# A change to a kernel

A Trainium2 kernel in Tile for eight cores. Each change is traced through the code before it is run; then its result is given, and at the end why.

## The inputs

From the reference program:

~~~python
kernel_name = 'mk_conv_preact_d2_conv_nhwc768_r4_8c146f'
_drawn_inputs = setup_float32
def setup_float32(seed: int=0):
    np.random.seed(seed)
    _w = jnp.asarray
    def _rec_inputs():
        import jax
        import jax.numpy as jnp
        _gk = jax.random.key(0)
        x = -0.0001538 + 1 * jax.random.normal(jax.random.fold_in(_gk, 1), (8, 32, 32, 192), jnp.float32)
        return x
    x = _rec_inputs()
    def _L0_conv_setup():
        import jax, jax.numpy as jnp
        import numpy as np
        DIM = 192
        NUM_HEADS = 12
        key = jax.random.key(0)
        k1, k2, k3 = jax.random.split(key, 3)
        x = jax.random.normal(k1, (8, 32, 32, DIM), dtype=jnp.float32)
        lim_qkv = float(np.sqrt(6.0 / (DIM + 3 * DIM)))
        lim_o = float(np.sqrt(6.0 / (DIM + DIM)))
        w_qkv = jax.random.uniform(k2, (DIM, 3 * DIM), jnp.float32, -lim_qkv, lim_qkv)
        w_o = jax.random.uniform(k3, (DIM, DIM), jnp.float32, -lim_o, lim_o)
        return {'x': x, 'w_qkv': w_qkv, 'w_o': w_o}
    _L0_conv_all = _L0_conv_setup()
    _L0_conv_in = {k: v for k, v in _L0_conv_all.items() if k in ('w_qkv', 'w_o')}
    del _L0_conv_all
    def _L1_conv_setup():
        import jax, jax.numpy as jnp
        import numpy as np
        DIM = 192
        NUM_BLOCKS = 4
        BLOCK = DIM // NUM_BLOCKS
        SCALE = 0.02
        def _block_mul(t, w):
            return jnp.einsum('...bd,bdk->...bk', t, w)
        key = jax.random.key(0)
        ks = jax.random.split(key, 7)
        x = jax.random.normal(ks[0], (8, 16, 16, DIM), dtype=jnp.float32)
        w1 = SCALE * jax.random.normal(ks[1], (2, NUM_BLOCKS, BLOCK, BLOCK), dtype=jnp.float32)
        b1 = SCALE * jax.random.normal(ks[2], (2, NUM_BLOCKS, BLOCK), dtype=jnp.float32)
        w2 = SCALE * jax.random.normal(ks[3], (2, NUM_BLOCKS, BLOCK, BLOCK), dtype=jnp.float32)
        b2 = SCALE * jax.random.normal(ks[4], (2, NUM_BLOCKS, BLOCK), dtype=jnp.float32)
        lim = 1.0 / np.sqrt(DIM)
        bias_w = jax.random.uniform(ks[5], (DIM, DIM), minval=-lim, maxval=lim, dtype=jnp.float32)
        bias_b = jax.random.uniform(ks[6], (DIM,), minval=-lim, maxval=lim, dtype=jnp.float32)
        return {'x': x, 'w1': w1, 'b1': b1, 'w2': w2, 'b2': b2, 'bias_w': bias_w, 'bias_b': bias_b}
    _L1_conv_all = _L1_conv_setup()
    _L1_conv_in = {k: v for k, v in _L1_conv_all.items() if k in ('w1', 'b1', 'w2', 'b2', 'bias_w', 'bias_b')}
    del _L1_conv_all
    return {'x': x, 'L0_conv_w_qkv': _L0_conv_in['w_qkv'], 'L0_conv_w_o': _L0_conv_in['w_o'], 'L1_conv_w1': _L1_conv_in['w1'], 'L1_conv_b1': _L1_conv_in['b1'], 'L1_conv_w2': _L1_conv_in['w2'], 'L1_conv_b2': _L1_conv_in['b2'], 'L1_conv_bias_w': _L1_conv_in['bias_w'], 'L1_conv_bias_b': _L1_conv_in['bias_b']}
def setup_float32(seed=0):
    import zlib
    import numpy as np
    out = dict(_drawn_inputs(seed))
    spreads = {}
    factors = {'L1_conv_w1': 3.392, 'L1_conv_b1': 8.0, 'L1_conv_w2': 2.739}
    for name, (base, spread) in spreads.items():
        noise = np.random.default_rng([zlib.crc32(name.encode()), seed]).standard_normal(out[name].shape)
        drawn = base * np.exp(spread * noise) if base else spread * noise
        out[name] = jnp.asarray(drawn.astype(out[name].dtype))
    for name, factor in factors.items():
        out[name] = (out[name] * factor).astype(out[name].dtype)
    return out
def setup_inputs():
    return {k: jnp.asarray(v).astype(jnp.bfloat16) for k, v in setup_float32(0).items()}
~~~

## The kernel

This version passes the check below.

~~~python
from collections import deque
import contextlib
import ml_dtypes
import numpy as np
import concourse.bass as bass
import concourse.tile as tile
from concourse import mybir
from concourse.libnrt import PhysicalAddress, get_dma_mask_from_physical, logical_to_physical_core_id
BF = mybir.dt.bfloat16
F32 = mybir.dt.float32
U32 = mybir.dt.uint32
ACT = mybir.ActivationFunctionType
ALU = mybir.AluOpType
RG = [list(range(8))]
PIECES = [(0, 0, 0, 64), (0, 0, 64, 128), (0, 1, 0, 128), (1, 0, 0, 128), (1, 1, 0, 64), (1, 1, 64, 128)]
SAFE = 240.0
def input_shard_spec():
    return {"x": (("core_a", "core_b", "hbm"), None, None, None)}
def _consts():
    p = np.arange(128)[:, None]
    a = np.arange(4)[None, :]
    tok = p * 4 + a
    h, w = tok // 32, tok % 32
    ke = np.arange(272)
    kh = np.concatenate([2 * (ke // 17), 2 * (ke // 17) + 1])
    kw = np.concatenate([ke % 17, ke % 17])
    th = 2 * np.pi * ((h[:, :, None] * kh + w[:, :, None] * kw) % 32) / 32.0
    fwd = np.concatenate([np.cos(th), -np.sin(th)], axis=2) / 32.0
    c = np.where((kw == 0) | (kw == 16), 1.0, 2.0) / 32.0
    thi = th.transpose(2, 1, 0).reshape(544, 512)
    ire = c[:, None] * np.cos(thi)
    iim = -c[:, None] * np.sin(thi)
    inv = np.zeros((128, 10, 512))
    for par in range(2):
        o = 272 * par
        for j in range(2):
            inv[:, 4 * par + j] = ire[o + j * 128:o + (j + 1) * 128]
            inv[:, 4 * par + 2 + j] = iim[o + j * 128:o + (j + 1) * 128]
        inv[64 * par:64 * par + 16, 8 + par] = ire[o + 256:o + 272]
        inv[64 * par + 32:64 * par + 48, 8 + par] = iim[o + 256:o + 272]
    bf = ml_dtypes.bfloat16
    g = np.kron(np.eye(16), np.ones((6, 6)) / 6144.0).astype(np.float32)
    blk = np.zeros((128, 6), np.float32)
    blk[:, 0:4] = np.kron(np.eye(4), np.ones((32, 1)))
    blk[0, 4] = blk[32, 4] = blk[64, 5] = blk[96, 5] = 1 / 6144.0
    return fwd.astype(bf), inv.astype(bf), g, blk
def kernel(tc, ins, outs):
    nc = tc.nc
    x = ins["x"]
    out = outs[0]
    fwd_np, inv_np, g_np, blk_np = _consts()
    fwd_d = nc.inline_tensor(fwd_np, name="c_fwd")
    inv_d = nc.inline_tensor(inv_np, name="c_inv")
    g_d = nc.inline_tensor(g_np, name="c_g")
    blk_d = nc.inline_tensor(blk_np, name="c_blk")
    V, S, P, T = nc.vector, nc.scalar, nc.gpsimd, nc.tensor
    W, NCH = 256, 4
    with contextlib.ExitStack() as es:
        es.enter_context(tc.manual_schedule(engines={mybir.EngineType.PE, mybir.EngineType.SP}))
        cst = es.enter_context(tc.sbuf_pool(name="cst", bufs=1))
        ppool = es.enter_context(tc.sbuf_pool(name="pp", bufs=8))
        wk = es.enter_context(tc.sbuf_pool(name="wk", bufs=2))
        dq = es.enter_context(tc.tile_pool(name="dq", bufs=1, space=bass.MemoryType.DRAM))
        xs = cst.tile([128, 2, 2, 2, 192], BF, name="xs")
        xv = x[:, :, :, :].flatten().rearrange("(s p a c) -> p s a c", s=2, p=128, a=4)
        for h, eng in ((0, nc.sync), (1, nc.scalar)):
            eng.dma_start(out=xs[:, h].rearrange("p s a c -> p s (a c)"), in_=xv[:, :, 2 * h:2 * h + 2].rearrange("p s a c -> p s (a c)"))
        def of_u(t, u):
            return t[:, u // 4, u % 2, (u // 2) % 2, :]
        warm = cst.tile([128, 512], BF, name="warm")
        V.memset(warm[:].bitcast(U32), 0)
        ident = cst.tile([128, 128], BF, name="ident")
        P.memset(ident[:], 1.0)
        P.affine_select(ident[:], ident[:], pattern=[[-1, 128]], compare_op=ALU.is_equal, fill=0.0, base=0, channel_multiplier=1)
        wqkv = cst.tile([96, 2, 576], BF, name="wqkv")
        nc.scalar.dma_start(out=wqkv[:], in_=ins["L0_conv_w_qkv"][:, :].rearrange("(a p) n -> p a n", p=96))
        blk = cst.tile([128, 6], F32, name="blk")
        nc.sync.dma_start(out=blk[:], in_=blk_d[:, :])
        gm = cst.tile([96, 96], F32, name="gm")
        nc.sync.dma_start(out=gm[:], in_=g_d[:, :])
        wo = cst.tile([96, 2, 192], BF, name="wo")
        nc.sync.dma_start(out=wo[:], in_=ins["L0_conv_w_o"][:, :].rearrange("(a p) n -> p a n", p=96))
        bw = cst.tile([96, 2, 192], BF, name="bw")
        nc.sync.dma_start(out=bw[:], in_=ins["L1_conv_bias_w"][:, :].rearrange("(a p) n -> p a n", p=96))
        w1bd = cst.tile([96, 2, 3, 96], BF, name="w1bd")
        w2bd = cst.tile([96, 2, 2, 96], BF, name="w2bd")
        wqp = cst.tile([96, 2, 12, 32], BF, name="wqp")
        wkp = cst.tile([96, 2, 12, 32], BF, name="wkp")
        V.memset(wkp[:].bitcast(U32), 0)
        V.memset(wqp[:].bitcast(U32), 0)
        ones = cst.tile([128, 32], BF, name="ones")
        V.memset(ones[:], 1.0)
        P.memset(w1bd[:].bitcast(U32), 0)
        P.memset(w2bd[:].bitcast(U32), 0)
        for hf in range(2):
            for b in range(2):
                sl = slice(48 * b, 48 * b + 48)
                nc.sync.dma_start(out=w1bd[sl, hf, 0:2, sl], in_=ins["L1_conv_w1"][:, 2 * hf + b, :, :].rearrange("r d k -> d r k"))
                nc.sync.dma_start(out=w2bd[sl, hf, :, sl], in_=ins["L1_conv_w2"][:, 2 * hf + b, :, :].rearrange("r d k -> d r k"))
        b1 = cst.tile([96, 2, 2], BF, name="b1")
        b2c = cst.tile([96, 2, 2], BF, name="b2c")
        for hf in range(2):
            nc.sync.dma_start(out=b1[:, :, hf:hf + 1], in_=ins["L1_conv_b1"][:, 2 * hf:2 * hf + 2, :].rearrange("r b k -> (b k) r").unsqueeze(2))
            nc.sync.dma_start(out=b2c[:, :, hf:hf + 1], in_=ins["L1_conv_b2"][:, 2 * hf:2 * hf + 2, :].rearrange("r b k -> (b k) r").unsqueeze(2))
        brow = cst.tile([97, 2, 2, 96], BF, name="brow")
        nc.sync.dma_start(out=brow[96:97, :, :, :], in_=ins["L1_conv_b2"][:, :, :].rearrange("r (h b) k -> h r (b k)", h=2).unsqueeze(0))
        bbrow = cst.tile([97, 192], BF, name="bbrow")
        nc.sync.dma_start(out=bbrow[96:97, :], in_=ins["L1_conv_bias_b"][:].unsqueeze(0))
        fwd = cst.tile([128, 4, 1088], BF, name="fwd")
        inv = cst.tile([128, 10, 512], BF, name="inv")
        for t in range(0, 4, 2):
            nc.sync.dma_start(out=fwd[:, t:t + 2, :], in_=fwd_d[:, t:t + 2, :])
        nc.sync.dma_start(out=inv[:], in_=inv_d[:, :, :])
        pid = nc.sync.partition_id()
        for hf in range(2):
            P.tensor_copy(wkp[:, hf, :, 0:16], wqkv[:, hf, 192:384].rearrange("p (h d) -> p h d", h=12))
        for hf in range(2):
            P.tensor_copy(wqp[:, hf, :, 0:16], wqkv[:, hf, 0:192].rearrange("p (h d) -> p h d", h=12))
        vaug = cst.tile([128, 8, 12, 17], BF, name="vaug")
        V.memset(vaug[:, :, :, 16:17], 1.0)
        mhalf = cst.tile([96, 2], F32, name="mhalf")
        P.memset(mhalf[:], -0.5)
        xT = cst.tile([96, 2, 1024], BF, name="xT")
        xn = cst.tile([96, 2, 1024], BF, name="xn")
        qT = cst.tile([128, 3, 1024], BF, name="qT")
        kT = cst.tile([128, 3, 1024], BF, name="kT")
        ats = [cst.tile([128, 2, 192], BF, name=f"at{c}") for c in range(NCH)]
        x1 = cst.tile([128, 8, 192], BF, name="x1")
        x1T = cst.tile([97, 2, 1024], BF, name="x1T")
        r1 = cst.tile([97, 2, 560], BF, name="r1")
        i1 = cst.tile([96, 2, 560], BF, name="i1")
        sums = cst.tile([96, 2, 2, NCH], F32, name="sums")
        def rstd_from(mean, ex2, name):
            var = wk.tile([96, 2], F32, name=f"var{name}", bufs=1)
            for hf in range(2):
                V.scalar_tensor_tensor(var[:, hf:hf + 1], mean[:, hf:hf + 1], mean[:, hf:hf + 1], ex2[:, hf:hf + 1], ALU.mult, ALU.subtract, reverse1=True)
            V.tensor_scalar(var[:], var[:], 0.0, 1e-5, ALU.max, ALU.add)
            rs = wk.tile([96, 2], F32, name=f"rs{name}", bufs=1)
            anchor["pow"] = P.tensor_tensor(rs[:], var[:], mhalf[:], ALU.pow)
            return rs
        anchor = {}
        def later(ins, name):
            tc.add_manual_dep(ins.ins, anchor[name].ins.name, mybir.DependencyInfo(mybir.DependencyClass.NoSync, mybir.DependencyReason.SCHED_ONLY))
        def qk_proj(dst, wp, g, c0, c1, ps, eng):
            n = c1 - c0
            for hf in range(2):
                T.matmul(ps[:, 0:n], wp[:, hf, 4 * g:4 * g + 4, :].rearrange("p h d -> p (h d)"), xn[:, hf, c0:c1], start=hf == 0, stop=hf == 1)
            if eng == 0:
                V.tensor_copy(dst[:, g, c0:c1], ps[:, 0:n])
            else:
                S.copy(dst[:, g, c0:c1], ps[:, 0:n])
        with tc.psum_pool(name="ps0", bufs=1) as ps0:
            tcols = (0, 256, 512, 1024)
            xTp = [ps0.tile([96, 2, tcols[i + 1] - tcols[i]], BF, name=f"xTp{i}") for i in range(3)]
            xsq = wk.tile([128, 2, 2, 2, 192], BF, name="xsq", bufs=1)
            for h in range(2):
                V.tensor_tensor(xsq[:, h], xs[:, h], xs[:, h], ALU.mult)
            sp = ps0.tile([128, 192], F32, name="sp")
            def col_sums(k, h):
                for a in range(2):
                    for s in range(2):
                        q = 2 * k + s
                        T.matmul(sp[32 * q:32 * q + 32, :], ones[:], (xs, xsq)[k][:, h, s, a, :], start=(h, a) == (0, 0), stop=(h, a) == (1, 1), tile_position=(0, 32 * q), skip_group_check=True)
            def tr(u):
                i = min(u // 2, 2)
                o = u * 128 - tcols[i]
                for hf in range(2):
                    T.transpose(xTp[i][:, hf, o:o + 128], of_u(xs, u)[:, hf * 96:(hf + 1) * 96], ident[:])
            col_sums(0, 0)
            tr(0)
            col_sums(0, 1)
            col_sums(1, 0)
            col_sums(1, 1)
            red = wk.tile([128, 32], F32, name="red", bufs=1)
            V.tensor_reduce(red[:], sp[:].rearrange("p (g c) -> p g c", c=6), mybir.AxisListType.X, ALU.add)
            redx = wk.tile([128, 32, 6], F32, name="redx", bufs=1)
            V.tensor_copy(redx[:], red[:].unsqueeze(2).broadcast_to([128, 32, 6]))
            tr(1)
            S.copy(xT[:, :, 0:256], xTp[0][:])
            tr(2)
            tr(3)
            S.copy(xT[:, :, 256:512], xTp[1][:])
            gp = ps0.tile([96, 2, 2], F32, name="gp")
            for hf in range(2):
                T.matmul(gp[:, hf, :], redx[:, 16 * hf:16 * hf + 16, :].rearrange("p g c -> p (g c)"), blk[:, 4:6], start=True, stop=True)
            for u in range(4, 8):
                tr(u)
            for hf in range(2):
                S.copy(xT[:, hf, 512:1024], xTp[2][:, hf, :])
            gs1 = wk.tile([96, 2, 2], F32, name="gs1", bufs=1)
            V.tensor_copy(gs1[:], gp[:])
            rs1 = rstd_from(gs1[:, :, 0], gs1[:, :, 1], "1")
            def normalize(c0, c1):
                return [V.tensor_scalar(xn[:, hf, c0:c1], xT[:, hf, c0:c1], gs1[:, hf, 0:1], rs1[:, hf:hf + 1], ALU.subtract, ALU.mult) for hf in range(2)]
            normalize(0, 256)
            kq = [ps0.tile([128, 256], F32, name=f"kq{i}") for i in range(2)]
            for hf in range(2):
                for i, w in enumerate((wkp, wqp)):
                    T.matmul(kq[i][:], w[:, hf, 0:4, :].rearrange("p h d -> p (h d)"), xn[:, hf, 0:256], start=hf == 0, stop=hf == 1)
            anchor["k"] = V.tensor_copy(kT[:, 0, 0:256], kq[0][:])
            S.copy(qT[:, 0, 0:256], kq[1][:])
            for c0, c1 in ((256, 512), (512, 1024)):
                for ins in normalize(c0, c1):
                    later(ins, "k")
        rcv, ys = {}, []
        setup = [P.memset(x1T[96:97, :, :].bitcast(U32), 0x3F803F80), P.memset(r1[0:96, :, 544:560], 0.0),
                 P.memset(r1[96:97, :, :].bitcast(U32), 0x3F803F80), P.memset(i1[:, :, 544:560], 0.0)]
        for h in range(2):
            ys.append(cst.tile([128, 2, 2, 192], BF, name=f"y{h}"))
            for s in range(2):
                rcv[h, s] = cst.tile([128, 7, 2, 192], BF, name=f"rcv{h}{s}")
                setup.append(P.memset(rcv[h, s][:].bitcast(U32), 0))
        for ins in setup:
            later(ins, "pow")
        part = cst.tile([96, 2, 4, 272], F32, name="part")
        pbf = cst.tile([96, 2, 4, 272], BF, name="pbf")
        xf = cst.tile([96, 2, 4, 272], BF, name="xf")
        w2cr = cst.tile([97, 2, 192], BF, name="w2cr")
        w2ci = cst.tile([96, 2, 192], BF, name="w2ci")
        bwT = cst.tile([96, 2, 192], BF, name="bwT")
        b1f = cst.tile([96, 2, 2], F32, name="b1f")
        psA = es.enter_context(tc.psum_pool(name="psA", bufs=1, reuse_waits="tile"))
        psM = es.enter_context(tc.psum_pool(name="psM", bufs=1, reuse_waits="tile"))
        def mbank(k):
            pool, tag = ((psM, "m"), (psA, "av"))[k]
            return pool.tile([128, 512], F32, name="mb", tag=tag)
        def v_proj(tp, k):
            ps = mbank(k)[:, 0:384].rearrange("p (t n) -> p t n", t=2)
            for i in range(2):
                t = 2 * tp + i
                for hf in range(2):
                    T.matmul(ps[:, i, :], xn[:, hf, t * 128:(t + 1) * 128], wqkv[:, hf, 384:576], start=hf == 0, stop=hf == 1)
            V.tensor_copy(vaug[:, 2 * tp:2 * tp + 2, :, 0:16], ps.rearrange("p t (h d) -> p t h d", h=12))
        def setup_w2(hf):
            def run():
                tp = psM.tile([96, 2, 96], BF, name="w2t", tag="m")
                for r in range(2):
                    T.transpose(tp[:, r, :], w2bd[:, hf, r, :], ident[0:96, 0:96])
                w2t = wk.tile([96, 2, 96], BF, name="w2ts", bufs=2)
                V.tensor_copy(w2t[:], tp[:])
                setup_state[hf] = w2t
            def run2():
                w2t = setup_state[hf]
                pp = psM.tile([97, 3, 96], F32, name="w2p", tag="m")
                T.matmul(pp[0:96, 0, :], w2t[:, 0, :], w2bd[:, hf, 1, :], start=True, stop=True)
                T.matmul(pp[0:96, 1, :], w2t[:, 1, :], w2bd[:, hf, 1, :], start=True, stop=True)
                T.matmul(pp[96:97, 2, :], b2c[:, 0, hf:hf + 1], w2bd[:, hf, 1, :], start=True, stop=True)
                later(V.tensor_copy(w2cr[0:96, hf, 0:96], w2bd[:, hf, 0, :]), "k")
                V.tensor_copy(w2cr[0:96, hf, 96:192], pp[0:96, 0, :])
                later(V.tensor_scalar(w2ci[:, hf, 0:96], w2bd[:, hf, 1, :], -1.0, None, ALU.mult), "k")
                V.tensor_tensor(w2ci[:, hf, 96:192], w2bd[:, hf, 0, :], pp[0:96, 1, :], ALU.subtract)
                later(V.tensor_copy(w2cr[96:97, hf, 0:96], brow[96:97, hf, 0, :]), "k")
                V.tensor_tensor(w2cr[96:97, hf, 96:192], pp[96:97, 2, :], brow[96:97, hf, 1, :], ALU.add)
            return [run, run2]
        setup_state = {}
        def setup_misc():
            later(V.tensor_scalar(w1bd[:, :, 2, :], w1bd[:, :, 1, :], -1.0, None, ALU.mult), "k")
            later(V.tensor_copy(b1f[:], b1[:]), "k")
            bp = psM.tile([96, 2, 192], BF, name="bwt", tag="m")
            for ci in range(2):
                for oi in range(2):
                    T.transpose(bp[:, ci, oi * 96:(oi + 1) * 96], bw[:, oi, ci * 96:(ci + 1) * 96], ident[0:96, 0:96])
            V.tensor_copy(bwT[:], bp[:])
        order = [(c, g) for g in range(3) for c in (0, 1)] + [(c, g) for c in (2, 3) for g in range(3)]
        qkmax = cst.tile([128, 2, 3, 4], F32, name="qkmax")
        guard = {}
        def guard_abs(i, t, g, h, after):
            ins = V.tensor_reduce(qkmax[:, i, g, h:h + 1], t[:, g, h * 256:(h + 1) * 256], mybir.AxisListType.X, ALU.max, apply_absolute_value=True)
            tc.add_manual_dep(ins.ins, after.ins.name, mybir.DependencyInfo(mybir.DependencyClass.NoSync, mybir.DependencyReason.SCHED_ONLY))
        def guard_flag():
            qk = wk.tile([128, 2, 3], F32, name="qk", bufs=1)
            V.tensor_reduce(qk[:], qkmax[:], mybir.AxisListType.X, ALU.max)
            bnd = wk.tile([128, 3], F32, name="bnd", bufs=1)
            V.tensor_tensor(bnd[:], qk[:, 0, :], qk[:, 1, :], ALU.mult)
            bp = mbank(0)
            for g in range(3):
                T.matmul(bp[0:1, 4 * g:4 * g + 4], bnd[:, g:g + 1], blk[:, 0:4], start=True, stop=True)
            top = wk.tile([1, 1], F32, name="top", bufs=1)
            V.tensor_reduce(top[:], bp[0:1, 0:12], mybir.AxisListType.X, ALU.max)
            flag = wk.tile([1, 1], U32, name="flag", bufs=1)
            V.tensor_scalar(flag[:], top[:], SAFE, None, ALU.is_le)
            guard["safe"] = nc.values_load(flag[0:1, 0:1], min_val=0, max_val=1, skip_runtime_bounds_check_because="a comparison gives 0 or 1")
        banks = [(c, g, kp, j) for c, g in order for kp in range(4) for j in range(4)]
        tiles = [banks[i:i + 3] for i in range(0, len(banks), 3)]
        NT = len(tiles)
        ptiles = {}
        avp = {}
        fills = deque()
        credit = [0]
        def fill(cost, fn):
            fills.append((cost, fn))
        def run_fill():
            if fills and credit[0] >= fills[0][0]:
                cost, fn = fills.popleft()
                credit[0] -= cost
                fn()
        def post_norm(c, g, av):
            rc = wk.tile([128, 2, 4, 1], F32, name="rc")
            V.reciprocal(rc[:], av[:, :, :, 16:17])
            o = ats[c][:, :, 64 * g:64 * g + 64].rearrange("p q (j d) -> p q j d", j=4)
            V.tensor_tensor(o, av[:, :, :, 0:16], rc[:].broadcast_to([128, 2, 4, 16]), ALU.mult)
        def post_tr(c, at):
            atp = psM.tile([96, 2, W], BF, name="atp", tag="m")
            for hf in range(2):
                for q in range(2):
                    T.transpose(atp[:, hf, q * 128:(q + 1) * 128], at[:, q, hf * 96:(hf + 1) * 96], ident[:])
            aT = wk.tile([96, 2, W], BF, name="aT")
            V.tensor_copy(aT[:], atp[:])
            return aT
        def post_x1(c, aT, q, k=0):
            xp = mbank(k)[:, 0:192]
            for hf in range(2):
                T.matmul(xp, aT[:, hf, q * 128:(q + 1) * 128], wo[:, hf, :], start=hf == 0, stop=hf == 1)
            V.tensor_tensor(x1[:, 2 * c + q, :], xp, of_u(xs, 2 * c + q), ALU.add)
        def post_xeo(c):
            xeo = wk.tile([128, 2, 192], BF, name="xeo")
            V.tensor_tensor(xeo[:, 0, :], x1[:, 2 * c, :], x1[:, 2 * c + 1, :], ALU.add)
            V.tensor_tensor(xeo[:, 1, :], x1[:, 2 * c, :], x1[:, 2 * c + 1, :], ALU.subtract)
            return xeo
        def post_x1T(c, aT, oh, k=0):
            xtp = mbank(k)[0:96, 0:W]
            for hf in range(2):
                T.matmul(xtp, wo[:, hf, oh * 96:(oh + 1) * 96], aT[:, hf, :], start=hf == 0, stop=hf == 1)
            cs = slice(c * W, (c + 1) * W)
            V.scalar_tensor_tensor(x1T[0:96, oh, cs], xtp, 0.0, xT[:, oh, cs], ALU.add, ALU.add, accum_out=sums[:, oh, 0, c:c + 1])
            sq = wk.tile([96, W], BF, name="sqs")
            if c == NCH - 1:
                S.activation(sq[:], x1T[0:96, oh, cs], ACT.Square, accum_out=sums[:, oh, 1, c:c + 1])
            else:
                V.scalar_tensor_tensor(sq[:], x1T[0:96, oh, cs], 0.0, x1T[0:96, oh, cs], ALU.add, ALU.mult, accum_out=sums[:, oh, 1, c:c + 1])
        def post_dft(cs, xeos, hf, f):
            dp = psM.tile([96, 272], F32, name="dp", tag="m")
            for n, (c, xeo) in enumerate(zip(cs, xeos)):
                T.matmul(dp[:], xeo[:, f % 2, hf * 96:(hf + 1) * 96], fwd[:, c, f * 272:(f + 1) * 272], start=n == 0, stop=n == len(cs) - 1)
            if cs[0] == 0:
                V.tensor_copy(part[:, hf, f, :], dp[:])
            else:
                V.tensor_tensor(pbf[:, hf, f, :], dp[:], part[:, hf, f, :], ALU.add)
        xeos = {}
        def queue_post(c, at):
            st = xeos[c] = {}
            fill(430, lambda: st.update(aT=post_tr(c, at)))
            fill(320, lambda: post_x1(c, st["aT"], 0))
            fill(320, lambda: (post_x1(c, st["aT"], 1), st.update(xeo=post_xeo(c))))
            fill(430, lambda: post_x1T(c, st["aT"], 0))
            fill(430, lambda: post_x1T(c, st["aT"], 1))
            if c == 0:
                return
            cs = (0, 1) if c == 1 else (c,)
            for hf in range(2):
                for f in range(4):
                    fill(230 * len(cs), lambda hf=hf, f=f: post_dft(cs, [xeos[k]["xeo"] for k in cs], hf, f))
        psS = es.enter_context(tc.psum_pool(name="psS", bufs=1, reuse_waits="tile"))
        big = psS.tile([128, 6, 512], F32, name="big")
        if True:
            def emit_scores(i):
                ps = big[:, 3 * (i % 2):3 * (i % 2) + 3, :]
                for k in range(2):
                    for b, (c, g, kp, j) in enumerate(tiles[i]):
                        r = slice(32 * j, 32 * j + 16)
                        kt = 2 * kp + k
                        T.matmul(ps[:, b, k * W:(k + 1) * W], kT[r, g, kt * 128:(kt + 1) * 128], qT[r, g, c * W:(c + 1) * W], start=True, stop=True, tile_position=(32 * j, 0))
                pt = ppool.tile([128, 3, 2, W], BF, name="pt", tag="pt")
                S.activation(pt[:].rearrange("p a k w -> p (a k w)"), ps.rearrange("p a w -> p (a w)"), ACT.Exp, scale=0.25)
                ptiles[i] = pt
            def emit_av(unit):
                i, b, (c, g, kp, j) = unit
                if (kp, j) == (0, 0):
                    avp[c, g] = mbank(1)[:, 0:136].rearrange("p (q h d) -> p q h d", q=2, h=4)
                for k in range(2):
                    for q in range(2):
                        last["mm"] = T.matmul(avp[c, g][:, q, j, :], ptiles[i][:, b, k, q * 128:(q + 1) * 128], vaug[:, 2 * kp + k, 4 * g + j, :],
                                 start=(kp, j, k, q) == (0, 0, 0, 0), stop=(kp, j, k, q) == (3, 3, 1, 1), skip_group_check=True)
                if (kp, j) == (3, 3) and (c, g) != order[-1]:
                    post_norm(c, g, avp[c, g])
                    if g == 2 and c < NCH - 1:
                        queue_post(c, ats[c])
                    return False
                return True
            def safe_attention():
                q_d = dq.tile([12, 8, 16, 128], BF, name="q_d")
                k_d = dq.tile([12, 16, 1024], BF, name="k_d")
                v_d = dq.tile([12, 8, 128, 17], BF, name="v_d")
                a_d = dq.tile([12, 8, 128, 16], BF, name="a_d")
                for h in range(12):
                    r = slice(32 * (h % 4), 32 * (h % 4) + 16)
                    nc.sync.dma_start(out=q_d[h].rearrange("u d t -> d u t"), in_=qT[r, h // 4, :].rearrange("d (u t) -> d u t", u=8))
                    nc.sync.dma_start(out=k_d[h], in_=kT[r, h // 4, :])
                    nc.sync.dma_start(out=v_d[h].rearrange("u t d -> t u d"), in_=vaug[:, :, h, :])
                kh = wk.tile([16, 1024], BF, name="kh", bufs=1)
                vh = wk.tile([128, 8, 17], BF, name="vh", bufs=1)
                qh = wk.tile([16, 128], BF, name="qh", bufs=1)
                with tc.For_i(0, 12) as h:
                    nc.sync.dma_start(out=kh[:], in_=k_d[bass.ds(h, 1)].rearrange("o d t -> (o d) t"))
                    nc.sync.dma_start(out=vh[:], in_=v_d[bass.ds(h, 1)].rearrange("o u t d -> t (o u) d"))
                    with tc.For_i(0, 8) as u:
                        nc.sync.dma_start(out=qh[:], in_=q_d[bass.ds(h, 1), bass.ds(u, 1)].rearrange("o z d t -> (o z d) t"))
                        ps = big[:, 0:2, :]
                        for k in range(2):
                            T.matmul(ps[:, k, :], qh[:], kh[:, k * 512:(k + 1) * 512], start=True, stop=True)
                        nmx = wk.tile([128, 1], F32, name="nmx")
                        V.tensor_reduce(nmx[:], ps[:, 0:2, :].rearrange("p a w -> p (a w)"), mybir.AxisListType.X, ALU.max)
                        V.tensor_scalar(nmx[:], nmx[:], -0.25, None, ALU.mult)
                        pe = wk.tile([128, 1024], BF, name="pe", bufs=1)
                        S.activation(pe[:], ps[:, 0:2, :].rearrange("p a w -> p (a w)"), ACT.Exp, scale=0.25, bias=nmx[:])
                        tp = big[:, 3, :].bitcast(BF)
                        for kt in range(8):
                            T.transpose(tp[:, kt * 128:(kt + 1) * 128], pe[:, kt * 128:(kt + 1) * 128], ident[:])
                        pT = wk.tile([128, 1024], BF, name="pT", bufs=1)
                        V.tensor_copy(pT[:], tp)
                        av = mbank(0)
                        for kt in range(8):
                            T.matmul(av[:, 0:17], pT[:, kt * 128:(kt + 1) * 128], vh[:, kt, :], start=kt == 0, stop=kt == 7)
                        ri = wk.tile([128, 1], F32, name="ri")
                        V.reciprocal(ri[:], av[:, 16:17])
                        oh = wk.tile([128, 16], BF, name="oh")
                        V.tensor_scalar(oh[:], av[:, 0:16], ri[:], None, ALU.mult)
                        nc.sync.dma_start(out=a_d[bass.ds(h, 1), bass.ds(u, 1)].rearrange("o z t d -> (o z t) d"), in_=oh[:])
                for c in range(NCH):
                    for q in range(2):
                        nc.sync.dma_start(out=ats[c][:, q, :].rearrange("t (h d) -> t h d", h=12), in_=a_d[:, 2 * c + q, :, :].rearrange("h t d -> t h d"))
                for c in range(NCH - 1):
                    queue_post(c, ats[c])
                while fills:
                    fills.popleft()[1]()
                c, g = order[-1]
                V.tensor_copy(avp[c, g][:, :, :, 0:16], ats[c][:, :, 64 * g:64 * g + 64].rearrange("p q (j d) -> p q j d", j=4))
                V.memset(avp[c, g][:, :, :, 16:17], 1.0)
            early = {
                0: [lambda: qk_proj(kT, wkp, 0, 256, 512, mbank(0), 0), lambda: v_proj(0, 1)],
                1: [lambda: qk_proj(kT, wkp, 0, 512, 768, mbank(0), 0), lambda: v_proj(1, 1)],
                2: [lambda: qk_proj(kT, wkp, 0, 768, 1024, mbank(0), 0), lambda: v_proj(2, 1)],
                3: [lambda: qk_proj(qT, wqp, 0, 256, 512, mbank(0), 0), lambda: v_proj(3, 1)],
            }
            def queue_proj(d, w, g, c0, c1):
                for o in range(c0, c1, 256):
                    fill(430, lambda o=o: qk_proj(d, w, g, o, o + 256, mbank(0), 0))
            for g in (1, 2):
                queue_proj(qT, wqp, g, 0, 512)
                queue_proj(kT, wkp, g, 0, 1024)
            for g in range(3):
                queue_proj(qT, wqp, g, 512, 1024)
            fill(430, setup_misc)
            last = {}
            riders = deque((i, t, g, h) for i, t in enumerate((qT, kT)) for g in range(3) for h in range(4))
            for hf in range(2):
                for fn in setup_w2(hf):
                    fill(250, fn)
            avq = deque()
            for i in range(NT):
                emit_scores(i)
                avq.extend((i, b, u) for b, u in enumerate(tiles[i]))
                for fn in early.get(i, []):
                    fn()
                if i >= 4:
                    credit[0] = min(credit[0] + 470, 1000)
                    n = 0
                    while avq and avq[0][0] <= i - 2 and n < 4:
                        n += 1
                        if not emit_av(avq.popleft()):
                            break
                    run_fill()
                    if i >= 23 and riders:
                        guard_abs(*riders.popleft(), last["mm"])
                        if not riders:
                            fills.appendleft((100, guard_flag))
            while fills:
                fills.popleft()[1]()
            while avq:
                emit_av(avq.popleft())
            with tc.If(guard["safe"] == 0, name="guard"):
                safe_attention()
            post_norm(*order[-1], avp[order[-1]])
        n_bank = [0]
        def tbank():
            n_bank[0] += 1
            return big[:, (n_bank[0] - 1) % 6, :]
        c = NCH - 1
        dps = {}
        pieces = [(hf, f) for f in (0, 2, 1, 3) for hf in range(2)]
        for (hf, f) in pieces[:6]:
            dps[hf, f] = tbank()
            T.matmul(dps[hf, f][0:96, 0:272], ident[0:96, 0:96], pbf[:, hf, f, :], start=True, stop=False)
        aT = post_tr(c, ats[c])
        for q in range(2):
            post_x1(c, aT, q, 1 - q)
        xeo = post_xeo(c)
        for oh in range(2):
            post_x1T(c, aT, oh, 1 - oh)
        w1s = cst.tile([96, 2, 3, 96], BF, name="w1s")
        bwTs = cst.tile([97, 2, 192], BF, name="bwTs")
        n_ev = [0]
        def dft_last(hf, f):
            T.matmul(dps[hf, f][0:96, 0:272], xeo[:, f % 2, hf * 96:(hf + 1) * 96], fwd[:, c, f * 272:(f + 1) * 272], start=False, stop=True)
            lo = 1 if f == 0 else 0
            (S.copy if n_ev[0] % 2 else V.tensor_copy)(xf[:, hf, f, lo:], dps[hf, f][0:96, lo:272])
            if f == 0:
                V.tensor_copy(dc[:, hf, :], dps[hf, f][0:96, 0:1])
            n_ev[0] += 1
        dc = wk.tile([96, 2, 1], F32, name="dc", bufs=1)
        for (hf, f) in pieces[:6]:
            dft_last(hf, f)
        for (hf, f) in pieces[6:]:
            dps[hf, f] = tbank()
            T.matmul(dps[hf, f][0:96, 0:272], ident[0:96, 0:96], pbf[:, hf, f, :], start=True, stop=False)
            dft_last(hf, f)
        gp2 = mbank(1)[0:96, 0:16]
        T.matmul(gp2, gm[:], sums[:].rearrange("p a b c -> p (a b c)"), start=True, stop=True)
        gs2 = wk.tile([96, 2, 2], F32, name="gs2", bufs=1)
        V.tensor_reduce(gs2[:].rearrange("p a b -> p (a b)"), gp2.rearrange("p (ab c) -> p ab c", c=NCH), mybir.AxisListType.X, ALU.add)
        rs2 = rstd_from(gs2[:, :, 0], gs2[:, :, 1], "2")
        for hf in range(2):
            V.tensor_scalar(w1s[:, hf, :, :], w1bd[:, hf, :, :], rs2[:, hf:hf + 1], None, ALU.mult)
        V.scalar_tensor_tensor(xf[:, :, 0, 0:1], gs2[:, :, 0:1], -32.0, dc[:], ALU.mult, ALU.add)
        mneg = wk.tile([96, 2], BF, name="mneg", bufs=1)
        V.tensor_scalar(mneg[:], gs2[:, :, 0:1].rearrange("p a b -> p (a b)"), -1.0, None, ALU.mult)
        for hf in range(2):
            V.tensor_scalar(bwTs[0:96, hf, :], bwT[:, hf, :], rs2[:, hf:hf + 1], None, ALU.mult)
        def mlp1(par, hf):
            fs = slice(272 * par, 272 * par + 272)
            rp = tbank()[0:96, 0:272]
            T.matmul(rp, w1s[:, hf, 0, :], xf[:, hf, par, :], start=True, stop=False)
            T.matmul(rp, w1s[:, hf, 2, :], xf[:, hf, 2 + par, :], start=False, stop=True)
            S.activation(r1[0:96, hf, fs], rp, ACT.Relu, bias=b1f[:, 0, hf:hf + 1])
            ip = tbank()[0:96, 0:272]
            T.matmul(ip, w1s[:, hf, 1, :], xf[:, hf, par, :], start=True, stop=False)
            T.matmul(ip, w1s[:, hf, 0, :], xf[:, hf, 2 + par, :], start=False, stop=True)
            V.tensor_scalar(i1[:, hf, fs], ip, b1f[:, 1, hf:hf + 1], 0.0, ALU.add, ALU.max)
        Y = cst.tile([128, 9, 192], BF, name="Y")
        def mlp2(par, j):
            fs = slice(272 * par + j * 128, 272 * par + (j + 1) * 128)
            yp = tbank()[:, 0:384].rearrange("p (h n) -> p h n", h=2)
            for hf in range(2):
                T.matmul(yp[:, hf, :], r1[:, hf, fs], w2cr[:, hf, :], start=True, stop=False)
                T.matmul(yp[:, hf, :], i1[:, hf, fs], w2ci[:, hf, :], start=False, stop=True)
            ypv = yp.rearrange("p h (r c) -> p h r c", r=2)
            S.copy(Y[:, 4 * par + j, :].rearrange("p (h c) -> p h c", h=2), ypv[:, :, 0, :])
            V.tensor_copy(Y[:, 4 * par + 2 + j, :].rearrange("p (h c) -> p h c", h=2), ypv[:, :, 1, :])
        def mlp2_rest():
            yp = tbank()[:, 0:192].rearrange("p (h c) -> p h c", h=2)
            for par in range(2):
                fs = slice(272 * par + 256, 272 * par + 288)
                for ri in range(2):
                    q = 64 * par + 32 * ri
                    for hf in range(2):
                        T.matmul(yp[q:q + 32, hf, :], r1[:, hf, fs], w2cr[:, hf, 96 * ri:96 * ri + 96], start=True, stop=False, tile_position=(0, q))
                        T.matmul(yp[q:q + 32, hf, :], i1[:, hf, fs], w2ci[:, hf, 96 * ri:96 * ri + 96], start=False, stop=True, tile_position=(0, q))
            S.copy(Y[:, 8, :].rearrange("p (h c) -> p h c", h=2), yp)
        bx = cst.tile([128, 4, 2, 192], F32, name="bx")
        def bias_tile(a):
            bp = tbank()[:, 0:384].rearrange("p (s n) -> p s n", s=2)
            for s in range(2):
                ts = slice((2 * a + s) * 128, (2 * a + s + 1) * 128)
                T.matmul(bp[:, s, :], x1T[0:96, 0, ts], bwTs[0:96, 0, :], start=True, stop=False)
                T.matmul(bp[:, s, :], x1T[0:97, 1, ts], bwTs[0:97, 1, :], start=False, stop=True)
            V.tensor_tensor(bx[:, a, :, :], bp, x1[:, 2 * a:2 * a + 2, :], ALU.add)
        mlp1(0, 0)
        mlp1(0, 1)
        rowp = mbank(0)
        for hf in range(2):
            T.matmul(rowp[96:97, 0:192], mneg[:, hf:hf + 1], bwTs[0:96, hf, :], start=hf == 0, stop=hf == 1)
        V.tensor_tensor(bwTs[96:97, 1, :], rowp[96:97, 0:192], bbrow[96:97, :], ALU.add)
        mlp1(1, 0)
        mlp1(1, 1)
        mlp2(0, 0)
        mlp2(0, 1)
        bias_tile(0)
        mlp2(1, 0)
        mlp2(1, 1)
        mlp2_rest()
        def inv_tile(a):
            ts = slice(a * 128, (a + 1) * 128)
            ep, op = tbank()[:, 0:192], tbank()[:, 0:192]
            for par, ps in ((0, ep), (1, op)):
                for j in range(4):
                    T.matmul(ps, inv[:, 4 * par + j, ts], Y[:, 4 * par + j, :], start=j == 0, stop=False)
                T.matmul(ps, inv[:, 8 + par, ts], Y[:, 8, :], start=False, stop=True)
            esb = wk.tile([128, 192], F32, name="esb")
            S.copy(esb[:], ep)
            sd = wk.tile([128, 2, 192], F32, name="sd")
            V.tensor_tensor(sd[:, 0, :], op, esb[:], ALU.add)
            V.tensor_tensor(sd[:, 1, :], esb[:], op, ALU.subtract)
            V.tensor_tensor(ys[a // 2][:, :, a % 2, :], sd[:], bx[:, a, :, :], ALU.add)
        for a in range(4):
            inv_tile(a)
            if a < 3:
                bias_tile(a + 1)
        ov = out[:, :, :, :].flatten().rearrange("(r s p a c) -> p r s a c", r=8, s=2, p=128, a=4)
        with tc.collective(replica_groups=RG, shared_outs=[r[:] for r in rcv.values()], sems=len(PIECES)) as cc:
            for arm in tc.SwitchCoreId([mybir.EngineType.Pool]):
                rank = arm.logical % 8
                base = arm.logical - rank
                p0 = logical_to_physical_core_id(base, arm.node_id_4)
                if rank:
                    pa = PhysicalAddress.from_phys(p0, node_id=arm.node_id_4)
                    mask = get_dma_mask_from_physical(int(arm) % 128, p0)
                    for i, (h, s, q0, q1) in enumerate(PIECES):
                        cc.remote_dma(rcv[h, s][q0:q1, rank - 1].rearrange("p a c -> p (a c)"), ys[h][q0:q1, s].rearrange("p a c -> p (a c)"),
                                      remote_sem=cc.sems[i], pid=pa.pnc, routing_id=pa.rid, dma_engine_mask=mask)
                else:
                    cc.wait_entry_barrier(synchronizes=[r[:] for r in rcv.values()])
                    tot = sum(bin(get_dma_mask_from_physical(logical_to_physical_core_id(base + r, arm.node_id_4), p0)).count("1") for r in range(1, 8))
                    for i, (h, s, q0, q1) in enumerate(PIECES):
                        cc.wait_inc(cc.sems[i], tot, acquire=[rcv[h, s][q0:q1]])
            for h in range(2):
                for s in range(2):
                    nc.sync.dma_start(out=ov[:, 0, s, 2 * h:2 * h + 2, :], in_=ys[h][:, s], cond=pid == 0)
                for (ph, s, q0, q1) in PIECES:
                    if ph == h:
                        nc.sync.dma_start(out=ov[q0:q1, 1:8, s, 2 * h:2 * h + 2, :], in_=rcv[h, s][q0:q1], cond=pid == 0)
~~~

## The check

Each version is built for the chip and then run in the instruction-level simulator with its race detector on. The run must end, and the outputs must be finite and agree with the reference within bounds. A version can fail by a data race, a semaphore race, a deadlock, NaN or inf, wrong values, a read of memory that it has not written, or a refusal by the build. The simulator fills memory that was never written with NaN and refuses most reads of bytes that still belong to an earlier tile. Tile gives a tile its slot at its first write; tiles of one tag take their slots in the order in which the code first writes them, while other ready work may be reordered; a deadlock over slots is found when the kernel is built.

## Change 1, to the kernel above

~~~diff
--- before.py
+++ after.py
@@ -324,10 +324,7 @@
             cs = slice(c * W, (c + 1) * W)
             V.scalar_tensor_tensor(x1T[0:96, oh, cs], xtp, 0.0, xT[:, oh, cs], ALU.add, ALU.add, accum_out=sums[:, oh, 0, c:c + 1])
             sq = wk.tile([96, W], BF, name="sqs")
-            if c == NCH - 1:
-                S.activation(sq[:], x1T[0:96, oh, cs], ACT.Square, accum_out=sums[:, oh, 1, c:c + 1])
-            else:
-                V.scalar_tensor_tensor(sq[:], x1T[0:96, oh, cs], 0.0, x1T[0:96, oh, cs], ALU.add, ALU.mult, accum_out=sums[:, oh, 1, c:c + 1])
+            V.scalar_tensor_tensor(sq[:], x1T[0:96, oh, cs], 0.0, x1T[0:96, oh, cs], ALU.add, ALU.mult, accum_out=sums[:, oh, 1, c:c + 1])
         def post_dft(cs, xeos, hf, f):
             dp = psM.tile([96, 272], F32, name="dp", tag="m")
             for n, (c, xeo) in enumerate(zip(cs, xeos)):
@@ -350,18 +347,18 @@
             for hf in range(2):
                 for f in range(4):
                     fill(230 * len(cs), lambda hf=hf, f=f: post_dft(cs, [xeos[k]["xeo"] for k in cs], hf, f))
-        psS = es.enter_context(tc.psum_pool(name="psS", bufs=1, reuse_waits="tile"))
-        big = psS.tile([128, 6, 512], F32, name="big")
+        ps_scores = contextlib.ExitStack()
+        psS = ps_scores.enter_context(tc.psum_pool(name="psS", bufs=2, reuse_waits="tile"))
         if True:
             def emit_scores(i):
-                ps = big[:, 3 * (i % 2):3 * (i % 2) + 3, :]
+                ps = psS.tile([128, 3, 512], F32, name="sps", tag="s")
                 for k in range(2):
                     for b, (c, g, kp, j) in enumerate(tiles[i]):
                         r = slice(32 * j, 32 * j + 16)
                         kt = 2 * kp + k
                         T.matmul(ps[:, b, k * W:(k + 1) * W], kT[r, g, kt * 128:(kt + 1) * 128], qT[r, g, c * W:(c + 1) * W], start=True, stop=True, tile_position=(32 * j, 0))
                 pt = ppool.tile([128, 3, 2, W], BF, name="pt", tag="pt")
-                S.activation(pt[:].rearrange("p a k w -> p (a k w)"), ps.rearrange("p a w -> p (a w)"), ACT.Exp, scale=0.25)
+                S.activation(pt[:].rearrange("p a k w -> p (a k w)"), ps[:].rearrange("p a w -> p (a w)"), ACT.Exp, scale=0.25)
                 ptiles[i] = pt
             def emit_av(unit):
                 i, b, (c, g, kp, j) = unit
@@ -395,15 +392,19 @@
                     nc.sync.dma_start(out=vh[:], in_=v_d[bass.ds(h, 1)].rearrange("o u t d -> t (o u) d"))
                     with tc.For_i(0, 8) as u:
                         nc.sync.dma_start(out=qh[:], in_=q_d[bass.ds(h, 1), bass.ds(u, 1)].rearrange("o z d t -> (o z d) t"))
-                        ps = big[:, 0:2, :]
+                        ps = [tbank() for _ in range(2)]
                         for k in range(2):
-                            T.matmul(ps[:, k, :], qh[:], kh[:, k * 512:(k + 1) * 512], start=True, stop=True)
+                            T.matmul(ps[k][:], qh[:], kh[:, k * 512:(k + 1) * 512], start=True, stop=True)
                         nmx = wk.tile([128, 1], F32, name="nmx")
-                        V.tensor_reduce(nmx[:], ps[:, 0:2, :].rearrange("p a w -> p (a w)"), mybir.AxisListType.X, ALU.max)
+                        mx = wk.tile([128, 2], F32, name="mx")
+                        for k in range(2):
+                            V.tensor_reduce(mx[:, k:k + 1], ps[k][:], mybir.AxisListType.X, ALU.max)
+                        V.tensor_reduce(nmx[:], mx[:], mybir.AxisListType.X, ALU.max)
                         V.tensor_scalar(nmx[:], nmx[:], -0.25, None, ALU.mult)
                         pe = wk.tile([128, 1024], BF, name="pe", bufs=1)
-                        S.activation(pe[:], ps[:, 0:2, :].rearrange("p a w -> p (a w)"), ACT.Exp, scale=0.25, bias=nmx[:])
-                        tp = big[:, 3, :].bitcast(BF)
+                        for k in range(2):
+                            S.activation(pe[:, k * 512:(k + 1) * 512], ps[k][:], ACT.Exp, scale=0.25, bias=nmx[:])
+                        tp = tbank()[:].bitcast(BF)
                         for kt in range(8):
                             T.transpose(tp[:, kt * 128:(kt + 1) * 128], pe[:, kt * 128:(kt + 1) * 128], ident[:])
                         pT = wk.tile([128, 1024], BF, name="pT", bufs=1)
@@ -426,6 +427,8 @@
                 c, g = order[-1]
                 V.tensor_copy(avp[c, g][:, :, :, 0:16], ats[c][:, :, 64 * g:64 * g + 64].rearrange("p q (j d) -> p q j d", j=4))
                 V.memset(avp[c, g][:, :, :, 16:17], 1.0)
+                for k in dps:
+                    preload(k)
             early = {
                 0: [lambda: qk_proj(kT, wkp, 0, 256, 512, mbank(0), 0), lambda: v_proj(0, 1)],
                 1: [lambda: qk_proj(kT, wkp, 0, 512, 768, mbank(0), 0), lambda: v_proj(1, 1)],
@@ -464,47 +467,66 @@
                         guard_abs(*riders.popleft(), last["mm"])
                         if not riders:
                             fills.appendleft((100, guard_flag))
+            ps_scores.close()
+            psT = es.enter_context(tc.psum_pool(name="psT", bufs=6, reuse_waits="tile"))
+            def tbank():
+                return psT.tile([128, 512], F32, name="tb", tag="t")
+            pieces = [(hf, f) for f in (0, 2, 1, 3) for hf in range(2)]
+            dps = {}
+            def preload(k):
+                hf, f = pieces[k]
+                T.matmul(dps[k][0:96, 0:272], ident[0:96, 0:96], pbf[:, hf, f, :], start=True, stop=False)
             while fills:
                 fills.popleft()[1]()
+            while avq[0][0] < NT - 1:
+                emit_av(avq.popleft())
+            for k in range(3):
+                dps[k] = tbank()
+                preload(k)
             while avq:
                 emit_av(avq.popleft())
+            c = NCH - 1
+            xtp = [tbank()[0:96, 0:W]]
+            x1p = tbank()[:, 0:384].rearrange("p (q n) -> p q n", q=2)
+            xtp.append(tbank()[0:96, 0:W])
+            for q in range(2):
+                T.matmul(x1p[:, q, :], ident[:], of_u(xs, 2 * c + q), start=q == 0, stop=False, skip_group_check=True)
             with tc.If(guard["safe"] == 0, name="guard"):
                 safe_attention()
             post_norm(*order[-1], avp[order[-1]])
-        n_bank = [0]
-        def tbank():
-            n_bank[0] += 1
-            return big[:, (n_bank[0] - 1) % 6, :]
-        c = NCH - 1
-        dps = {}
-        pieces = [(hf, f) for f in (0, 2, 1, 3) for hf in range(2)]
-        for (hf, f) in pieces[:6]:
-            dps[hf, f] = tbank()
-            T.matmul(dps[hf, f][0:96, 0:272], ident[0:96, 0:96], pbf[:, hf, f, :], start=True, stop=False)
         aT = post_tr(c, ats[c])
+        dps[3] = mbank(1)
+        preload(3)
         for q in range(2):
-            post_x1(c, aT, q, 1 - q)
+            for hf in range(2):
+                T.matmul(x1p[:, q, :], aT[:, hf, q * 128:(q + 1) * 128], wo[:, hf, :], start=False, stop=(q, hf) == (1, 1), skip_group_check=True)
+        for oh in range(2):
+            for hf in range(2):
+                T.matmul(xtp[oh], wo[:, hf, oh * 96:(oh + 1) * 96], aT[:, hf, :], start=hf == 0, stop=hf == 1)
+        S.copy(x1[:, 2 * c:2 * c + 2, :], x1p)
         xeo = post_xeo(c)
+        cs = slice(c * W, (c + 1) * W)
         for oh in range(2):
-            post_x1T(c, aT, oh, 1 - oh)
+            V.scalar_tensor_tensor(x1T[0:96, oh, cs], xtp[oh], 0.0, xT[:, oh, cs], ALU.add, ALU.add, accum_out=sums[:, oh, 0, c:c + 1])
+            sq = wk.tile([96, W], BF, name="sqs")
+            S.activation(sq[:], x1T[0:96, oh, cs], ACT.Square, accum_out=sums[:, oh, 1, c:c + 1])
         w1s = cst.tile([96, 2, 3, 96], BF, name="w1s")
         bwTs = cst.tile([97, 2, 192], BF, name="bwTs")
-        n_ev = [0]
-        def dft_last(hf, f):
-            T.matmul(dps[hf, f][0:96, 0:272], xeo[:, f % 2, hf * 96:(hf + 1) * 96], fwd[:, c, f * 272:(f + 1) * 272], start=False, stop=True)
+        dc = wk.tile([96, 2, 1], F32, name="dc", bufs=1)
+        def dft_last(k):
+            hf, f = pieces[k]
+            T.matmul(dps[k][0:96, 0:272], xeo[:, f % 2, hf * 96:(hf + 1) * 96], fwd[:, c, f * 272:(f + 1) * 272], start=False, stop=True)
             lo = 1 if f == 0 else 0
-            (S.copy if n_ev[0] % 2 else V.tensor_copy)(xf[:, hf, f, lo:], dps[hf, f][0:96, lo:272])
+            (V.tensor_copy if k in (1, 4, 6) else S.copy)(xf[:, hf, f, lo:], dps[k][0:96, lo:272])
             if f == 0:
-                V.tensor_copy(dc[:, hf, :], dps[hf, f][0:96, 0:1])
-            n_ev[0] += 1
-        dc = wk.tile([96, 2, 1], F32, name="dc", bufs=1)
-        for (hf, f) in pieces[:6]:
-            dft_last(hf, f)
-        for (hf, f) in pieces[6:]:
-            dps[hf, f] = tbank()
-            T.matmul(dps[hf, f][0:96, 0:272], ident[0:96, 0:96], pbf[:, hf, f, :], start=True, stop=False)
-            dft_last(hf, f)
-        gp2 = mbank(1)[0:96, 0:16]
+                V.tensor_copy(dc[:, hf, :], dps[k][0:96, 0:1])
+        for k in range(4):
+            dft_last(k)
+        for k in range(4, 8):
+            dps[k] = tbank()
+            preload(k)
+            dft_last(k)
+        gp2 = mbank(0)[0:96, 0:16]
         T.matmul(gp2, gm[:], sums[:].rearrange("p a b c -> p (a b c)"), start=True, stop=True)
         gs2 = wk.tile([96, 2, 2], F32, name="gs2", bufs=1)
         V.tensor_reduce(gs2[:].rearrange("p a b -> p (a b)"), gp2.rearrange("p (ab c) -> p ab c", c=NCH), mybir.AxisListType.X, ALU.add)
@@ -551,9 +573,10 @@
             bp = tbank()[:, 0:384].rearrange("p (s n) -> p s n", s=2)
             for s in range(2):
                 ts = slice((2 * a + s) * 128, (2 * a + s + 1) * 128)
-                T.matmul(bp[:, s, :], x1T[0:96, 0, ts], bwTs[0:96, 0, :], start=True, stop=False)
+                T.matmul(bp[:, s, :], ident[:], x1[:, 2 * a + s, :], start=True, stop=False)
+                T.matmul(bp[:, s, :], x1T[0:96, 0, ts], bwTs[0:96, 0, :], start=False, stop=False)
                 T.matmul(bp[:, s, :], x1T[0:97, 1, ts], bwTs[0:97, 1, :], start=False, stop=True)
-            V.tensor_tensor(bx[:, a, :, :], bp, x1[:, 2 * a:2 * a + 2, :], ALU.add)
+            S.copy(bx[:, a, :, :], bp)
         mlp1(0, 0)
         mlp1(0, 1)
         rowp = mbank(0)
@@ -562,12 +585,13 @@
         V.tensor_tensor(bwTs[96:97, 1, :], rowp[96:97, 0:192], bbrow[96:97, :], ALU.add)
         mlp1(1, 0)
         mlp1(1, 1)
+        bias_tile(0)
         mlp2(0, 0)
         mlp2(0, 1)
-        bias_tile(0)
         mlp2(1, 0)
         mlp2(1, 1)
         mlp2_rest()
+        bias_tile(1)
         def inv_tile(a):
             ts = slice(a * 128, (a + 1) * 128)
             ep, op = tbank()[:, 0:192], tbank()[:, 0:192]
@@ -575,15 +599,13 @@
                 for j in range(4):
                     T.matmul(ps, inv[:, 4 * par + j, ts], Y[:, 4 * par + j, :], start=j == 0, stop=False)
                 T.matmul(ps, inv[:, 8 + par, ts], Y[:, 8, :], start=False, stop=True)
-            esb = wk.tile([128, 192], F32, name="esb")
-            S.copy(esb[:], ep)
-            sd = wk.tile([128, 2, 192], F32, name="sd")
-            V.tensor_tensor(sd[:, 0, :], op, esb[:], ALU.add)
-            V.tensor_tensor(sd[:, 1, :], esb[:], op, ALU.subtract)
-            V.tensor_tensor(ys[a // 2][:, :, a % 2, :], sd[:], bx[:, a, :, :], ALU.add)
+            t = wk.tile([128, 2, 192], F32, name="t")
+            V.tensor_tensor(t[:], ep.unsqueeze(1).broadcast_to([128, 2, 192]), bx[:, a, :, :], ALU.add)
+            V.tensor_tensor(ys[a // 2][:, 0, a % 2, :], t[:, 0, :], op, ALU.add)
+            V.tensor_tensor(ys[a // 2][:, 1, a % 2, :], t[:, 1, :], op, ALU.subtract)
         for a in range(4):
             inv_tile(a)
-            if a < 3:
+            if 0 < a < 3:
                 bias_tile(a + 1)
         ov = out[:, :, :, :].flatten().rearrange("(r s p a c) -> p r s a c", r=8, s=2, p=128, a=4)
         with tc.collective(replica_groups=RG, shared_outs=[r[:] for r in rcv.values()], sems=len(PIECES)) as cc:
~~~

### Trace

1. The diff, in order.
   - `post_x1T`: the ACT `Square` arm goes and the Vector form stays.
   - Scores: `big` (6 banks) becomes `psS`, `bufs=2`, tag "s", `[128, 3, 512]`.
   - `safe_attention`: the score banks and `tp` come from `tbank()`; new `mx`; Exp in two halves; `preload` repeated at the end.
   - After the loop: `ps_scores.close()`, then `psT` with six one-bank "t" slots; three preloads before the last AV units; `x1p` preloaded before the `If`.
   - Tail: chunk 3 is inlined, `dps[3]` uses the "av" bank, `gp2` uses the "m" bank.
   - `bias_tile`: x1 is added by an identity matmul, and ACT copies the result out. `bias_tile(0)` and `(1)` move.
   - `inv_tile`: `t` replaces `esb` and `sd`.

2. PSUM space. One "s" tile is 3*512*4 = 6144 bytes, three banks; two make six. With "av" and "m" that is eight of eight. `ps_scores.close()` runs after tile 63's scores are emitted, and `psT` then takes six banks. `ps_scores` was opened after `psA` and `psM`, so its close is innermost. The total stays at eight.

3. Score slots by hand. Tile 0 takes slot 0, tile 1 slot 1, and tile 2 waits for the Exp of tile 0. Tile 62 sits in slot 0 and tile 63 in slot 1. The first `psT` writes must wait for the Exps of those tiles. Could that circle? Exp 62 and 63 need score matmuls already on the queue and a "pt" slot of eight. For tile 63 that slot was tile 55's, whose AV units were emitted earlier (four per trip against three added). No circle.

4. The loop `while avq[0][0] < NT - 1`. There are 12*16 = 192 banks, so NT = 64. The three units of tile 63 are always in `avq`, since the main loop pops only units with index at most 61. The index `[0]` never meets an empty deque. Order (3,2) ends at unit 191, in tile 63, so the final `emit_av` skips `post_norm` as before.

5. Who writes `pbf` before `preload(0..2)`? `post_dft` for c = 2, queued when (2,2) finishes. That is bank 144, tile 47, well before the loop ends. `while fills` drains it ahead of the preloads. `guard_flag` is in the same queue, so `guard["safe"]` exists too.

6. "t" slots at the `If`. The names held are `dps[0..2]`, `xtp[0]`, `x1p`, `xtp[1]`: six of six. Does `safe_attention` then starve? A slot is given at the first write. Before the `If` only `dps[0..2]` and `x1p` are written, so four slots are taken. Inside, `ps[0]` and `ps[1]` take the last two. `tp` is the seventh, and its transposes read `pe`, which is written by the Exps that are the last readers of `ps[0]` and `ps[1]`. A slot comes free before `tp` needs one. After the loop `tp` is released by the copy into `pT`, and `xtp[0]`, `xtp[1]` are first written after the `If`. The suspicion ends at the first-write rule.

7. Inside the safe branch. `tbank`, `dps` and `preload` are bound before the call, and `dps` then holds keys 0, 1, 2. `pbf` is rewritten by the repeated posts, and the repeated `preload` has `start=True`, which by the Trainium skill's PSUM page clears the bank's bits and overwrites. So the old partial goes. `x1p` holds only `xs`, which the branch does not alter. `mx` columns 0 and 1 are both written before the reduction. Is the branch taken? q and k have a deviation near 0.7, maxima near 2.5, and 16 products give about 100 against 240, so it is probably skipped. Whether a group check objects to a restart of an open group there is not shown.

8. `x1p` bits. q = 0 has `start=True` and clears the bank; q = 1 has `start=False` on other columns, finds clear bits and overwrites. The four `wo` matmuls then add. Nothing else writes that bank in between. `S.copy` then gives xs + projection for token tiles 6 and 7, once rounded to bf16, as before.

9. `dps[3] = mbank(1)`. The "av" slot is held by `avp[3,2]`, whose last reader is `post_norm`. That is Vector work issued before, dependent on no later PE instruction; `post_tr` ahead on PE needs it too. `gp2` on "m" follows `atp`, released by the copy to `aT`, and `rowp` follows `gp2`. Both queues advance.

10. `dps[4..7]`. Six "t" slots are full: `dps[0..2]`, `x1p`, `xtp[0]`, `xtp[1]`. `preload(4)` waits for one; `x1p` falls to `S.copy`, the `xtp` pair to the Vector adds, `dps[0]` to its evacuation. All depend on matmuls earlier on PE. k = 0, 1 are f = 0, so `dc` gets both halves, and column 0 of `xf` is written by the later mean correction. Pieces 0 to 7 are each evacuated once.

11. `sums[:, oh, 1, 3]` is still written, by the inlined ACT `Square`; columns 0 to 2 come from the Vector form. `gp2` reads all 16 values.

12. `bias_tile`. `ident[:]` times `x1` starts the group, two matmuls follow, and the second `s` starts after the first group has finished; clearing bits leaves its data. Row 96 of `bwTs` is written before `bias_tile(0)`. `bx` order: tiles 0 and 1 before the loop, 2 after `inv_tile(1)`, 3 after `inv_tile(2)`. Every `inv_tile(a)` finds its `bx[:, a]`.

13. `inv_tile` algebra. t = e + bx for both s; then t0 + o and t1 - o. The old sums were (o + e) + bx and (e - o) + bx. These are equal up to fp32 rounding. Each Vector instruction has one PSUM input (`ep` or `op`), which the Trainium skill's PSUM page permits. `t` is 1536 bytes per buffer against 768 + 1536 before, so SBUF shrinks. Two "t" banks per trip, plus one for bias, leave slack in six.

14. Forecast. The riskiest new access is the "t" allocation across the `If`, closed by slots given at first write with `ps` dying before `tp`. A lesser doubt is the restarted group in the untaken branch. No printed line leads to a failure, so a pass is expected.

Verdict before the run: it passes the check (chance of passing: 80 in 100).

### Result

The version deadlocked.

~~~text
concourse.bass_interp.DeadlockException: Deadlock detected!
Tile tb_2102 (needed by I-2031, BassTileConditionalBlock from kernel.py::494) is waiting for a slot of tag 't' of pool 'psT' (bufs=6); only 4 of that tag's slots are held (by tb_2008, tb_2010, tb_2012, tb_2027), but this control-flow block can't start until as many are free as its body uses.
If the tiles on a line above must be live at the same time, raise bufs= for their tag or give some of them another tag.
Core 0, ins I-2300, InstReciprocal from kernel.py::299 deadlocked waiting for instruction I-2295, InstMemset from kernel.py::429 to complete in instruction I-2300
Core 0, ins I-2300, InstReciprocal from kernel.py::299 deadlocked waiting for instruction I-2294, InstTensorCopy from kernel.py::428 to complete in instruction I-2300
Core 0, ins I-2301, InstTensorTensor from kernel.py::301 deadlocked waiting for instruction I-2146, InstDMACopy from kernel.py::422 to complete in instruction I-2301
Core 0, ins I-2301, InstTensorTensor from kernel.py::301 deadlocked waiting for instruction I-2294, InstTensorCopy from kernel.py::428 to complete in instruction I-2301
Core 0, ins I-2301, InstTensorTensor from kernel.py::301 deadlocked waiting for instruction I-2147, InstDMACopy from kernel.py::422 to complete in instruction I-2301
Core 0, ins I-2301, InstTensorTensor from kernel.py::301 deadlocked waiting for instruction I-2300, InstReciprocal from kernel.py::299 to complete in instruction I-2301
Core 0, ins I-2303, InstMatmult from kernel.py::306 deadlocked waiting for instruction I-2146, InstDMACopy from kernel.py::422 to complete in instruction I-2303
Core 0, ins I-2303, InstMatmult from kernel.py::306 deadlocked waiting for instruction I-2292, InstMatmult from kernel.py::331 to start in instruction I-2303
Core 0, ins I-2303, InstMatmult from kernel.py::306 deadlocked waiting for instruction I-2031, BassTileConditionalBlock from kernel.py::494 to start in instruction I-2303
[cut]
~~~

## Trying a fix

The message says the guard block I-2031 cannot start: tag 't' has six slots, four are held, and the block must find free at once all that its body uses. Recounted, the holders are `dps[0]`, `dps[1]`, `dps[2]` and `x1p`; `xtp` is not yet written. The change's body draws three: `ps[0]`, `ps[1]` and `tp = tbank()[:].bitcast(BF)`. Step 6 let `tp` reuse a score slot, but entry does not count on that. tb_2102 is likely `tp`. The holders are read only after the block, so no slot comes free; the other printed lines follow, and the rest is cut. A repair can cut the body's demand to two. `tp` can share tag "m" with `av`, which starts only after `tp` is copied to `pT`; all preloads stay early.

~~~diff
--- before.py
+++ after.py
@@ -405,5 +405,5 @@
                         for k in range(2):
                             S.activation(pe[:, k * 512:(k + 1) * 512], ps[k][:], ACT.Exp, scale=0.25, bias=nmx[:])
-                        tp = tbank()[:].bitcast(BF)
+                        tp = mbank(0)[:].bitcast(BF)
                         for kt in range(8):
                             T.transpose(tp[:, kt * 128:(kt + 1) * 128], pe[:, kt * 128:(kt + 1) * 128], ident[:])
~~~

The body then draws two "t" tiles, and 4 + 2 = 6. The one "m" slot serves `tp`, then `av`, in turn: `av` needs `pT`, whose copy is the last read of `tp`. That bank is already part of the body, and the PSUM total stays at eight banks. Left over are the restarted groups of `preload` in the branch and any fault in the tail that the build had not reached. Chance of passing: 82 in 100.

The patched version passed the check.

The run confirms that the guard block starts once `tp` leaves tag "t", and that no second fault appears in this check; the patched version was not run on a chip. It does not show which tile tb_2102 was. The patch cures the fault. It gives up the separate bank for `tp`: `tp` and `av` now take turns on "m". Moving the `x1p` preload behind the `If` is another place, at the cost of that early preload.

## Why change 1 failed

The deciding rule is the message's: the block "can't start until as many are free as its body uses". A tile live across the block, with its last reader behind it, keeps its slot throughout, so in the order of the code the block waits for work that follows it.

In the starting kernel the body sliced `big`, one tile already allocated, so it drew no slot there.

On a chip. The build stops while the instructions are being ordered, so no program exists and nothing reaches a chip.

The trace in hindsight. Step 6 went wrong. Its count of held slots was right, but it closed the matter with "A slot comes free before `tp` needs one". That assumed that slots are handed over inside the block as in straight-line code. No step asked what must be free for the block to start.

Two slots were free and the block still could not start, so reuse inside the body was not credited for this tag. The patched version, whose body draws two "t" tiles, passed. How "m", with one buffer, is counted when several of its tiles appear in the body is not shown.

The printed code offered the warning: three tiles drawn from `tbank()` under an `If`, and four tiles live across it that are consumed only afterwards. Step 14 repeated the first-write rule as the closing argument. The restarted group doubted there drew no objection from the check of the patched version. By step 7's estimate the branch was probably skipped in that run, so the pass is no evidence of how the restart behaves when it executes.

To carry over. When tiles drawn inside a runtime `If` share a pool tag with tiles live across it, add the slots already held to those the body draws and compare with `bufs` at the block's start. Here, reuse inside the body did not lower that demand.
